# Re-spacing the GpSimd gather stream with grouped delay memsets

A Trainium2 kernel in raw Bass, reviewed for correctness before it was run.

## The reference

~~~python
import numpy as np
import jax
import jax.numpy as jnp
def _softmax(x, axis=-1):
    return jax.nn.softmax(x, axis=axis)
def _gelu(x):
    return jax.nn.gelu(x, approximate=True)
def _silu(x):
    return jax.nn.silu(x)
def _sigmoid(x):
    return jax.nn.sigmoid(x)
def _layernorm(x, axis=-1, eps=1e-05):
    m = jnp.mean(x, axis=axis, keepdims=True)
    v = jnp.var(x, axis=axis, keepdims=True)
    return (x - m) / jnp.sqrt(v + eps)
def _scatter_add(tgt, idx, src, axis=0):
    return tgt.at[idx].add(src)
def _segment_sum(src, seg, n):
    return jax.ops.segment_sum(src, seg, n)
kernel_name = 'mk_dlrm_tower_d1_rec_r8_90793b'
def setup_inputs(seed: int=0):
    np.random.seed(seed)
    _w = jnp.asarray
    def _rec_inputs():
        import jax
        import jax.numpy as jnp
        _tk = jax.random.key(seed)
        dense_ctx = jax.random.normal(jax.random.fold_in(_tk, 190), (1024, 16), jnp.float32)
        ids = jnp.stack([jax.random.randint(jax.random.fold_in(_tk, 200 + f), (1024,), 0, v, jnp.int32) for f, v in enumerate([1250, 12500, 12500, 1250, 125000, 1250, 1000, 12500, 12500, 1250, 12500, 1250, 125000, 125000, 1000, 1000, 12500, 1000, 12500, 1000, 12500, 1000, 1250, 1000, 1250, 1250, 1000, 1000, 1250, 1000, 1000, 1000])], axis=1)
        tbl_0 = 0.05 * jax.random.normal(jax.random.fold_in(_tk, 500 + 0), (1250, 64), jnp.float32)
        tbl_1 = 0.05 * jax.random.normal(jax.random.fold_in(_tk, 500 + 1), (12500, 64), jnp.float32)
        tbl_2 = 0.05 * jax.random.normal(jax.random.fold_in(_tk, 500 + 2), (12500, 64), jnp.float32)
        tbl_3 = 0.05 * jax.random.normal(jax.random.fold_in(_tk, 500 + 3), (1250, 64), jnp.float32)
        tbl_4 = 0.05 * jax.random.normal(jax.random.fold_in(_tk, 500 + 4), (125000, 64), jnp.float32)
        tbl_5 = 0.05 * jax.random.normal(jax.random.fold_in(_tk, 500 + 5), (1250, 64), jnp.float32)
        tbl_6 = 0.05 * jax.random.normal(jax.random.fold_in(_tk, 500 + 6), (1000, 64), jnp.float32)
        tbl_7 = 0.05 * jax.random.normal(jax.random.fold_in(_tk, 500 + 7), (12500, 64), jnp.float32)
        tbl_8 = 0.05 * jax.random.normal(jax.random.fold_in(_tk, 500 + 8), (12500, 64), jnp.float32)
        tbl_9 = 0.05 * jax.random.normal(jax.random.fold_in(_tk, 500 + 9), (1250, 64), jnp.float32)
        tbl_10 = 0.05 * jax.random.normal(jax.random.fold_in(_tk, 500 + 10), (12500, 64), jnp.float32)
        tbl_11 = 0.05 * jax.random.normal(jax.random.fold_in(_tk, 500 + 11), (1250, 64), jnp.float32)
        tbl_12 = 0.05 * jax.random.normal(jax.random.fold_in(_tk, 500 + 12), (125000, 64), jnp.float32)
        tbl_13 = 0.05 * jax.random.normal(jax.random.fold_in(_tk, 500 + 13), (125000, 64), jnp.float32)
        tbl_14 = 0.05 * jax.random.normal(jax.random.fold_in(_tk, 500 + 14), (1000, 64), jnp.float32)
        tbl_15 = 0.05 * jax.random.normal(jax.random.fold_in(_tk, 500 + 15), (1000, 64), jnp.float32)
        tbl_16 = 0.05 * jax.random.normal(jax.random.fold_in(_tk, 500 + 16), (12500, 64), jnp.float32)
        tbl_17 = 0.05 * jax.random.normal(jax.random.fold_in(_tk, 500 + 17), (1000, 64), jnp.float32)
        tbl_18 = 0.05 * jax.random.normal(jax.random.fold_in(_tk, 500 + 18), (12500, 64), jnp.float32)
        tbl_19 = 0.05 * jax.random.normal(jax.random.fold_in(_tk, 500 + 19), (1000, 64), jnp.float32)
        tbl_20 = 0.05 * jax.random.normal(jax.random.fold_in(_tk, 500 + 20), (12500, 64), jnp.float32)
        tbl_21 = 0.05 * jax.random.normal(jax.random.fold_in(_tk, 500 + 21), (1000, 64), jnp.float32)
        tbl_22 = 0.05 * jax.random.normal(jax.random.fold_in(_tk, 500 + 22), (1250, 64), jnp.float32)
        tbl_23 = 0.05 * jax.random.normal(jax.random.fold_in(_tk, 500 + 23), (1000, 64), jnp.float32)
        tbl_24 = 0.05 * jax.random.normal(jax.random.fold_in(_tk, 500 + 24), (1250, 64), jnp.float32)
        tbl_25 = 0.05 * jax.random.normal(jax.random.fold_in(_tk, 500 + 25), (1250, 64), jnp.float32)
        tbl_26 = 0.05 * jax.random.normal(jax.random.fold_in(_tk, 500 + 26), (1000, 64), jnp.float32)
        tbl_27 = 0.05 * jax.random.normal(jax.random.fold_in(_tk, 500 + 27), (1000, 64), jnp.float32)
        tbl_28 = 0.05 * jax.random.normal(jax.random.fold_in(_tk, 500 + 28), (1250, 64), jnp.float32)
        tbl_29 = 0.05 * jax.random.normal(jax.random.fold_in(_tk, 500 + 29), (1000, 64), jnp.float32)
        tbl_30 = 0.05 * jax.random.normal(jax.random.fold_in(_tk, 500 + 30), (1000, 64), jnp.float32)
        tbl_31 = 0.05 * jax.random.normal(jax.random.fold_in(_tk, 500 + 31), (1000, 64), jnp.float32)
        _rk = jax.random.fold_in(_tk, 7)
        W_top1 = 0.0441942 * jax.random.normal(jax.random.fold_in(_tk, 801), (512, 512), jnp.float32)
        W_top2 = 0.0441942 * jax.random.normal(jax.random.fold_in(_tk, 802), (512, 256), jnp.float32)
        W_top3 = 0.0625 * jax.random.normal(jax.random.fold_in(_tk, 803), (256, 1), jnp.float32)
        b_top1 = jnp.zeros((512,), jnp.float32)
        b_top2 = jnp.zeros((256,), jnp.float32)
        return (dense_ctx, ids, tbl_0, tbl_1, tbl_2, tbl_3, tbl_4, tbl_5, tbl_6, tbl_7, tbl_8, tbl_9, tbl_10, tbl_11, tbl_12, tbl_13, tbl_14, tbl_15, tbl_16, tbl_17, tbl_18, tbl_19, tbl_20, tbl_21, tbl_22, tbl_23, tbl_24, tbl_25, tbl_26, tbl_27, tbl_28, tbl_29, tbl_30, tbl_31, W_top1, b_top1, W_top2, b_top2, W_top3)
    dense_ctx, ids, tbl_0, tbl_1, tbl_2, tbl_3, tbl_4, tbl_5, tbl_6, tbl_7, tbl_8, tbl_9, tbl_10, tbl_11, tbl_12, tbl_13, tbl_14, tbl_15, tbl_16, tbl_17, tbl_18, tbl_19, tbl_20, tbl_21, tbl_22, tbl_23, tbl_24, tbl_25, tbl_26, tbl_27, tbl_28, tbl_29, tbl_30, tbl_31, W_top1, b_top1, W_top2, b_top2, W_top3 = _rec_inputs()
    def _L0_rec_setup():
        import jax, jax.numpy as jnp
        import numpy as np
        BATCH = 256
        NUM_FIELDS = 32
        EMBED = 64
        NPAIRS = NUM_FIELDS * (NUM_FIELDS - 1) // 2
        ROW, COL = np.triu_indices(NUM_FIELDS, k=1)
        ROW = jnp.asarray(ROW)
        COL = jnp.asarray(COL)
        key = jax.random.key(seed)
        k1, k2 = jax.random.split(key)
        emb_inputs = jax.random.normal(k1, (BATCH, NUM_FIELDS, EMBED), dtype=jnp.float32)
        fan_in = NPAIRS * EMBED
        fan_out = EMBED * EMBED
        std = float(np.sqrt(2.0 / (fan_in + fan_out)))
        kernel = jax.random.normal(k2, (EMBED, NPAIRS, EMBED), dtype=jnp.float32) * std
        return {'emb_inputs': emb_inputs, 'kernel': kernel}
    _L0_rec_all = _L0_rec_setup()
    _L0_rec_in = {k: v for k, v in _L0_rec_all.items() if k in ('kernel',)}
    del _L0_rec_all
    return {'dense_ctx': dense_ctx, 'ids': ids, 'tbl_0': tbl_0, 'tbl_1': tbl_1, 'tbl_2': tbl_2, 'tbl_3': tbl_3, 'tbl_4': tbl_4, 'tbl_5': tbl_5, 'tbl_6': tbl_6, 'tbl_7': tbl_7, 'tbl_8': tbl_8, 'tbl_9': tbl_9, 'tbl_10': tbl_10, 'tbl_11': tbl_11, 'tbl_12': tbl_12, 'tbl_13': tbl_13, 'tbl_14': tbl_14, 'tbl_15': tbl_15, 'tbl_16': tbl_16, 'tbl_17': tbl_17, 'tbl_18': tbl_18, 'tbl_19': tbl_19, 'tbl_20': tbl_20, 'tbl_21': tbl_21, 'tbl_22': tbl_22, 'tbl_23': tbl_23, 'tbl_24': tbl_24, 'tbl_25': tbl_25, 'tbl_26': tbl_26, 'tbl_27': tbl_27, 'tbl_28': tbl_28, 'tbl_29': tbl_29, 'tbl_30': tbl_30, 'tbl_31': tbl_31, 'W_top1': W_top1, 'b_top1': b_top1, 'W_top2': W_top2, 'b_top2': b_top2, 'W_top3': W_top3, 'L0_rec_kernel': _L0_rec_in['kernel']}
def reference(dense_ctx, ids, tbl_0, tbl_1, tbl_2, tbl_3, tbl_4, tbl_5, tbl_6, tbl_7, tbl_8, tbl_9, tbl_10, tbl_11, tbl_12, tbl_13, tbl_14, tbl_15, tbl_16, tbl_17, tbl_18, tbl_19, tbl_20, tbl_21, tbl_22, tbl_23, tbl_24, tbl_25, tbl_26, tbl_27, tbl_28, tbl_29, tbl_30, tbl_31, W_top1, b_top1, W_top2, b_top2, W_top3, L0_rec_kernel):
    import jax
    import jax.numpy as jnp
    def _L0_rec_ref(emb_inputs, kernel):
        import jax, jax.numpy as jnp
        import numpy as np
        BATCH = 256
        NUM_FIELDS = 32
        EMBED = 64
        NPAIRS = NUM_FIELDS * (NUM_FIELDS - 1) // 2
        ROW, COL = np.triu_indices(NUM_FIELDS, k=1)
        ROW = jnp.asarray(ROW)
        COL = jnp.asarray(COL)
        p = emb_inputs[:, ROW]
        q = emb_inputs[:, COL]
        kp = jnp.einsum('bpj,ipj->bpi', p, kernel)
        outputs = jnp.sum(kp * q, axis=-1)
        return outputs[:, None, :]
    e = jnp.stack([tbl_0[ids[:, 0]], tbl_1[ids[:, 1]], tbl_2[ids[:, 2]], tbl_3[ids[:, 3]], tbl_4[ids[:, 4]], tbl_5[ids[:, 5]], tbl_6[ids[:, 6]], tbl_7[ids[:, 7]], tbl_8[ids[:, 8]], tbl_9[ids[:, 9]], tbl_10[ids[:, 10]], tbl_11[ids[:, 11]], tbl_12[ids[:, 12]], tbl_13[ids[:, 13]], tbl_14[ids[:, 14]], tbl_15[ids[:, 15]], tbl_16[ids[:, 16]], tbl_17[ids[:, 17]], tbl_18[ids[:, 18]], tbl_19[ids[:, 19]], tbl_20[ids[:, 20]], tbl_21[ids[:, 21]], tbl_22[ids[:, 22]], tbl_23[ids[:, 23]], tbl_24[ids[:, 24]], tbl_25[ids[:, 25]], tbl_26[ids[:, 26]], tbl_27[ids[:, 27]], tbl_28[ids[:, 28]], tbl_29[ids[:, 29]], tbl_30[ids[:, 30]], tbl_31[ids[:, 31]]], axis=1)
    z = _L0_rec_ref(e, L0_rec_kernel)
    z = z.reshape(z.shape[0], -1)
    h = jnp.concatenate([z, dense_ctx], axis=1)
    h = jnp.maximum(h @ W_top1 + b_top1, 0.0)
    h = jnp.maximum(h @ W_top2 + b_top2, 0.0)
    y = h @ W_top3
    return y
_drawn_inputs = setup_inputs
def setup_inputs(seed=0):
    import zlib
    import numpy as np
    out = dict(_drawn_inputs(seed))
    spreads = {'b_top1': (0.0, 0.1), 'b_top2': (0.0, 0.1)}
    factors = {'tbl_0': 8.0,
     'tbl_1': 8.0,
     'tbl_2': 8.0,
     'tbl_3': 8.0,
     'tbl_4': 8.0,
     'tbl_5': 8.0,
     'tbl_6': 8.0,
     'tbl_7': 8.0,
     'tbl_8': 8.0,
     'tbl_9': 8.0,
     'tbl_10': 8.0,
     'tbl_11': 8.0,
     'tbl_12': 8.0,
     'tbl_13': 8.0,
     'tbl_14': 8.0,
     'tbl_15': 8.0,
     'tbl_16': 8.0,
     'tbl_17': 8.0,
     'tbl_18': 8.0,
     'tbl_19': 8.0,
     'tbl_20': 8.0,
     'tbl_21': 8.0,
     'tbl_22': 8.0,
     'tbl_23': 8.0,
     'tbl_24': 8.0,
     'tbl_25': 8.0,
     'tbl_26': 8.0,
     'tbl_27': 8.0,
     'tbl_28': 8.0,
     'tbl_29': 8.0,
     'tbl_30': 8.0,
     'tbl_31': 8.0,
     'L0_rec_kernel': 8.0}
    for name, (base, spread) in spreads.items():
        noise = np.random.default_rng([zlib.crc32(name.encode()), seed]).standard_normal(out[name].shape)
        drawn = base * np.exp(spread * noise) if base else spread * noise
        out[name] = jnp.asarray(drawn.astype(out[name].dtype))
    for name, factor in factors.items():
        out[name] = (out[name] * factor).astype(out[name].dtype)
    return out
~~~

## The kernel before

This version passed the check below.

~~~python
import numpy as np
import concourse.bass as bass
from concourse import mybir
from contextlib import ExitStack
BATCH, FIELDS, EMBED, DENSE = 1024, 32, 64, 16
PAIRS = FIELDS * (FIELDS - 1) // 2
HID1, HID2 = 512, 256
P = 128
TILES = FIELDS // 2
SIZE = 256
BLOCKS = BATCH // SIZE
SUBS = SIZE // P
K_ORDER = []
for tile in range(TILES):
    K_ORDER += [((tile, s), (tile, s + 1)) for s in range(0, tile - 1, 2)]
    if tile % 4 == 3:
        K_ORDER.append(((tile - 2, tile - 3), (tile, tile - 1)))
    if tile % 8 == 7:
        K_ORDER.append((tile, None))
NK = len(K_ORDER)
IN_PASSES = [((tile, 0), (tile, 1)) for tile in range(2, TILES)]
DOUBLES = [double for double in K_ORDER if double not in IN_PASSES]
ND = len(DOUBLES)
QUADS = ND // 2
SLOTS = 16
ZGROUPS, ZROWS = 2, 4
NP = len(IN_PASSES) // 2 * SUBS
SUMS = 16
assert NK == 62 and ND == 48 and QUADS == 24 and NP == 14 and len(IN_PASSES) * 8 + DENSE == P
def k_of(d):
    return K_ORDER.index(DOUBLES[d])
def self_tile(tile, bank, half, side):
    return tile - 7 + 4 * side + 2 * bank + half
def z_row(d, bank, half, side):
    q, first = divmod(d, 2)
    column_tile = 32 * (2 * first + bank)
    return (side, column_tile + 2 * q + half) if q < SLOTS else (2, column_tile + 16 * side + 2 * (q - SLOTS) + half)
def pass_row(tile, bank, field):
    return 8 * (tile - 2) + 4 * bank + field
def tile_of(d):
    return DOUBLES[d][0] if DOUBLES[d][1] is None else DOUBLES[d][1][0]
def pass_of(j):
    return 2 + 2 * (j // SUBS), j % SUBS
URING, PRING, CRING, RING, LANES = 3, 8, 3, 8, 8
BURST = 4
def quads_behind(n):
    return range(max(0, n // 2 - 3), n // 2 - 1) if n % BURST == BURST - 1 else range(0)
LOOKED_UP = BLOCKS * TILES
SMALL, CHUNKS = 1000, 8
PART = SMALL // CHUNKS
BY_VECTOR = 6
BY_SCALAR = CHUNKS - BY_VECTOR
SPLIT = ((0, 112), (112, PART))
FIELD_AT = list(range(FIELDS))
for here, there in ((4, 14), (5, 15), (7, 17), (8, 19), (9, 21)):
    FIELD_AT[here], FIELD_AT[there] = there, here
FRONT = (2, 3, 0, 1, 4)
BY_PRODUCT = tuple(m for m, tile in enumerate(FRONT) if tile >= 2)
PRODUCTS, FIRST_SMALL = len(BY_PRODUCT), 4
def tile_at(m):
    b, tile = divmod(m, TILES)
    return b, FRONT[tile] if b == 0 and tile < len(FRONT) else tile
IN_Z_PS = BY_PRODUCT[1:]
def copied_first(m):
    return max([n + 1 for n in range(m) if (n in IN_Z_PS) == (m in IN_Z_PS)], default=0) if m < len(FRONT) else m
def rows_needed(b, tile):
    return b * TILES + max(FRONT.index(t) if b == 0 and t in FRONT else t for t in range(tile + 1)) + 1
def lane_count(m):
    return 32 * SUBS * (m // LANES + (m % LANES not in BY_PRODUCT))
AHEAD = 30
SPACED = 12
def pieces_in_front(m):
    return max(0, (4 * m - AHEAD) * (ND + NP) // (4 * TILES))
K_FIRST = [min(d for d, double in enumerate(K_ORDER) if (double[1] or double)[0] == tile) for tile in range(2, TILES)] + [NK]
K_AFTER_TILE = [max(0, tile - 3) for tile in range(2, TILES)]
START, GATHER, LANDING = 3.2, 1.25, 2.35
PIECE, QUAD, TURN, TRANSPOSE, COPY, FOLD, FILL, PRODUCT, COMPARE = 0.87, 0.87, 0.17, 0.33, 0.55, 0.5, 0.23, 3.5, 3.8
class Plan:
    def __init__(self):
        self.order, self.before, self.behind, self.quads, self.sums, self.folded = [], [], [], [], [], []
        self.fill = [0] * LOOKED_UP
        self.now, self.copied, self.issued, self.there, self.done, self.here = 5.6, 0, START, [], [], []
        self.open, self.passes, self.summed, self.folds, self.doubles, self.through, self.marks = [], 0, [], 0, 0, [0], [(0, 0, 0)]
        while self.doubles < BLOCKS * ND:
            self.step()
        while self.open:
            self.add_sums(SUMS, 0)
    def landed(self, m):
        while len(self.there) <= m:
            n = len(self.there)
            if n in BY_PRODUCT:
                self.there.append(6.0 + COMPARE * (tile_at(n)[1] - 1) - PRODUCT)
                continue
            self.issued = max(self.issued, self.done[n - RING] if n >= RING else 0, self.through[pieces_in_front(n)]) + 2 * SUBS * GATHER
            self.there.append(self.issued - GATHER + LANDING)
        return self.there[m]
    def count(self):
        m = len(self.done)
        return 2 if m >= TILES and m % 2 == 0 else 1
    def next_there(self):
        return self.landed(len(self.done) + self.count() - 1)
    def left(self):
        n = self.doubles
        while n < BLOCKS * ND and rows_needed(n // ND, tile_of(n % ND)) <= len(self.done):
            n += 1
        return n - self.doubles
    def pass_there(self):
        b, j = divmod(self.passes, NP)
        return b < BLOCKS and len(self.open) < CRING and rows_needed(b, pass_of(j)[0] + 1) <= len(self.done)
    def transpose(self, into):
        m, count = len(self.done), self.count()
        if self.next_there() > self.now:
            if m < len(FRONT) and m not in BY_PRODUCT:
                self.fill[m] = int(0.8 * (self.next_there() - self.now) / FILL)
            self.now = self.next_there()
        into.append((m, count))
        if m in BY_PRODUCT:
            self.now = max(self.now + PRODUCT, 6.0 + COMPARE * (tile_at(m)[1] - 1))
        else:
            self.now += TURN + TRANSPOSE * count
        self.done += [self.now] * count
        self.copied = self.now + COPY
    def step(self):
        left, more = self.left(), len(self.done) < LOOKED_UP
        if more and (left == 0 or left == 1 and len(self.done) < TILES):
            if self.next_there() > self.now and self.pass_there():
                self.add_pass()
                return
            self.transpose(self.here)
            if left == 0:
                if self.left() and self.pass_there():
                    self.add_pass()
                if len(self.done) < TILES or not self.left():
                    return
        self.add_double()
    def append(self, what):
        self.order.append(what)
        self.before.append(self.here)
        self.here = []
        self.behind.append([])
        self.quads.append(range(0))
        self.sums.append([])
        self.folded.append(None)
        self.now += PIECE
        self.through.append(self.now + PIECE)
        self.mark()
        self.add_sums(6 if len(self.open) == CRING or self.doubles >= (BLOCKS - 1) * ND else 4, 2)
    def mark(self, quads=0):
        self.marks.append((self.now, len(self.order), quads or self.marks[-1][2]))
    def in_front(self, m, part):
        first, last = (next(mark[0] for mark in self.marks if mark[1] == n * (ND + NP)) for n in (1, BLOCKS))
        due = first + (last - first) / (4 * (LOOKED_UP - TILES)) * (4 * (m - TILES) - AHEAD + part)
        return max(mark for mark in self.marks if mark[0] <= max(0, due))
    def add_double(self):
        n = self.doubles
        b, d = divmod(n, ND)
        if self.left() and rows_needed(b, tile_of(d)) == len(self.done):
            self.now = max(self.now, self.copied)
        self.append((b, d, None))
        self.doubles += 1
        if n % BURST == BURST - 1:
            if self.pass_there():
                self.add_pass()
            if self.pass_there() and len(self.open) < 2:
                self.add_pass()
            if len(self.done) < LOOKED_UP and self.next_there() <= self.now - 1.5:
                self.transpose(self.behind[-1])
            self.quads[-1] = quads_behind(n)
            self.now += TURN
            for quad in self.quads[-1]:
                self.now += QUAD
                self.mark(quad + 1)
            self.now += TURN
            if self.summed and len(self.order) > self.summed[0] + 3:
                self.summed.pop(0)
                self.folded[-1] = self.folds
                self.folds += 1
                self.now += FOLD
    def add_pass(self):
        b, j = divmod(self.passes, NP)
        self.append((b, None, j))
        self.open.append([len(self.order) - 1, b, j, 0])
        self.passes += 1
    def add_sums(self, count, distance):
        while count > 0 and self.open and self.open[0][0] <= len(self.order) - 1 - distance:
            n, b, j, first = self.open[0]
            end = min(SUMS, first + count)
            count -= end - first
            self.sums[-1].append((b, j, first, end))
            self.open[0][3] = end
            if end == SUMS:
                self.open.pop(0)
                if j == NP - 1:
                    self.summed.append(len(self.order))
PLAN = Plan()
AT = {what: n for n, what in enumerate(PLAN.order)}
PIECES = len(PLAN.order)
SELFS = [(b, d) for b, d, _ in PLAN.order if d is not None and DOUBLES[d][1] is None]
assert PIECES == len(AT) == BLOCKS * (ND + NP) and PLAN.folds == BLOCKS
def tower(nc, ids, first_ids, tables, kern, dense, w1, b1, w2, b2, w3, out):
    f32, f32r, u32 = mybir.dt.float32, mybir.dt.float32r, mybir.dt.uint32
    ALU, ACT = mybir.AluOpType, mybir.ActivationFunctionType
    with ExitStack() as ctx:
        def sb(name, shape, dt=f32):
            return ctx.enter_context(nc.sbuf_tensor(name, shape, dt))
        def pb(name, shape):
            return ctx.enter_context(nc.psum_tensor(name, shape, f32))
        def sem(name):
            return ctx.enter_context(nc.semaphore(name))
        k_sb = sb("k_sb", [P, NK, 2, P])
        rows = sb("rows", [P, TILES, BATCH])
        nat = sb("nat", [P, RING, SUBS, P])
        nat01 = sb("nat01", [P, 2, SUBS, 2, P])
        prod = sb("prod", [P, PRING, 2, 2, SIZE])
        with nc.sbuf_tensor("id_row", [1, 2 * SIZE * PRODUCTS], f32r) as id_row, nc.sbuf_tensor("one_row", [1, PART], f32r) as one_row:
            pass
        pass_prod = sb("pass_prod", [P, CRING, 2, 2, SIZE])
        z_nat = sb("z_nat", [P, 2, SUBS, P])
        zT = sb("zT", [P, ZROWS, BATCH])
        by_self = sb("by_self", [P, 2, 2, SIZE])
        w3_sb = sb("w3_sb", [P, HID2 // P])
        b1_sb = sb("b1_sb", [P, HID1 // P])
        b2_sb = sb("b2_sb", [P, HID2 // P])
        y_sb = sb("y_sb", [P, BATCH // 4])
        ids_sb = sb("ids_sb", [P, BATCH // P * FIELDS], u32)
        ident = sb("ident", [P, P])
        row_number = sb("row_number", [P, CHUNKS])
        sel = sb("sel", [P, 62])
        zeros = sb("zeros", [P, P])
        w1_sb, w2_sb = rows[:, :, 0:P], rows[:, 0:HID1 * HID2 // P // P, P:2 * P]
        def cols_of(b):
            return slice(b * SIZE, (b + 1) * SIZE)
        k_flat = k_sb.rearrange("p d s n -> p (d s n)")
        small = [rows[0:PART, n, 2 * SIZE:] for n in range(4)]
        ones = [rows[0:PART, 4 + n, 2 * SIZE:] for n in range(12)] + [zT[0:PART, n, 2 * SIZE:] for n in range(4)]
        for t in range(2, PRODUCTS):
            spare = k_flat[0:PART, (NK - 20 * (t - 1)) * 2 * P:(NK - 20 * (t - 2)) * 2 * P].rearrange("p (x n) -> p x n", n=2 * SIZE)
            small += [spare[:, CHUNKS + h] for h in range(2)]
            ones += [spare[:, c] for c in range(CHUNKS)]
        small = [table.rearrange("p (c n) -> p c n", c=CHUNKS) for table in small]
        one_line = prod.rearrange("p r b s n -> p (r b s n)")[0:1]
        small_ids = one_line[:, 0:2 * SIZE * PRODUCTS].bitcast(u32)
        id_numbers = prod.rearrange("p r b s n -> p (r b s n)")[0:PART, 20 * SIZE:20 * SIZE + 2 * SIZE * PRODUCTS].rearrange("p (t n) -> p t n", t=PRODUCTS)
        one_line = one_line[:, 8 * SIZE:8 * SIZE + PART]
        def h1T(g, cols):
            return k_flat[:, g * BATCH + cols.start:g * BATCH + cols.stop]
        def h2T(g, cols):
            return k_flat[:, (4 + g) * BATCH + cols.start:(4 + g) * BATCH + cols.stop]
        u_ps = pb("u_ps", [P, URING, 2, 2, SIZE])
        t_ps = pb("t_ps", [P, 2, SUBS, P])
        z_ps = pb("z_ps", [P, 2, SIZE])
        id_ps = [u_ps[0:PART, URING - 1, n].rearrange("p h n -> p (h n)") for n in range(2)]
        u_flat = u_ps.rearrange("p r h s n -> p (r h) (s n)")
        def h_ps(n):
            return u_flat[:, n % 6, :]
        zeros_there = sem("zeros_there")
        ids_in, ident_zero, ident_ready = sem("ids_in"), sem("ident_zero"), sem("ident_ready")
        row_number_ready, ones_ready = sem("row_number_ready"), sem("ones_ready")
        distance_ready, ones_by_act = sem("distance_ready"), sem("ones_by_act")
        small_ids_in, small_table_in = sem("small_ids_in"), [sem(f"small_table_in{t}") for t in range(PRODUCTS)]
        one_line_ready, one_row_ready, ids_copied, id_row_ready, ids_spread = sem("one_line_ready"), sem("one_row_ready"), sem("ids_copied"), sem("id_row_ready"), sem("ids_spread")
        sel_zero, sel_ready = sem("sel_zero"), sem("sel_ready")
        gathered = [sem(f"gathered{s}") for s in range(LANES)]
        transposed, rows_ready, by_self_in = sem("transposed"), sem("rows_ready"), sem("by_self_in")
        k_in = [sem(f"k_in{n}") for n in range(TILES)]
        u_ready, prod_ready, summed, z_out = sem("u_ready"), sem("prod_ready"), sem("summed"), sem("z_out")
        z_zero, pass_summed, z_transposed, zT_out = sem("z_zero"), sem("pass_summed"), sem("z_transposed"), sem("zT_out")
        dense_in = [sem(f"dense_in{b}") for b in range(BLOCKS)]
        w1_in, w2_in, small_in = sem("w1_in"), sem("w2_in"), sem("small_in")
        h1_ps_ready, h1_ready, h2_ps_ready, h2_ready = sem("h1_ps_ready"), sem("h1_ready"), sem("h2_ps_ready"), sem("h2_ready")
        y_ps_ready, y_ready, stored = sem("y_ps_ready"), sem("y_ready"), sem("stored")
        def nat_of(m, s):
            b, tile = tile_at(m)
            return nat01[:, b % 2, s, tile, :] if tile < 2 else nat[:, m % RING, s, :]
        block_done = [max(AT[b, ND - 1, None], AT[b, None, NP - 1]) + 1 for b in range(BLOCKS)]
        block = ctx.enter_context(nc.Block())
        @block.gpsimd
        def _(pool):
            nc.gpsimd.memset(ident[:], 0.0).then_inc(ident_zero, 1)
            pool.wait_ge(ident_zero, 1)
            nc.gpsimd.affine_select(out=ident[:], in_=ident[:], compare_op=ALU.not_equal, fill=1.0, base=0,
                                    pattern=[[-1, P]], channel_multiplier=1).then_inc(ident_ready, 1)
            nc.gpsimd.iota(row_number[:], [[1, CHUNKS]], base=0, channel_multiplier=CHUNKS,
                           allow_small_or_imprecise_dtypes=True).then_inc(row_number_ready, 1)
            pool.wait_ge(ids_in, 16)
            for m in range(LOOKED_UP):
                if m in BY_PRODUCT:
                    continue
                b, tile = tile_at(m)
                if m >= LANES:
                    pool.wait_ge(transposed, m - LANES + 1)
                if tile == 0 and b >= 2:
                    pool.wait_ge(prod_ready, AT[b - 2, None, NP - 1] + 1)
                for n in range(SUBS):
                    for h in range(2):
                        _, pieces, quads = PLAN.in_front(m, 2 * n + h)
                        if pieces:
                            pool.wait_ge(u_ready, pieces)
                        if quads:
                            pool.wait_ge(summed, quads)
                        if m >= SPACED:
                            nc.gpsimd.memset(zeros[:], 0.0).then_inc(zeros_there, 1)
                            pool.wait_ge(zeros_there, 4 * (m - SPACED) + 2 * n + h + 1)
                        f = 2 * tile + h
                        col = (b * SUBS + n) * FIELDS + f
                        pool.indirect_dma_start(
                            nat_of(m, n)[:, h * EMBED:(h + 1) * EMBED], None, tables[f],
                            bass.IndirectOffsetOnAxis(ids_sb[:, col:col + 1], 0)).then_inc(gathered[m % LANES], 16)
            for m in range(LOOKED_UP - LANES, LOOKED_UP):
                pool.wait_ge(gathered[m % LANES], lane_count(m))
        @block.sync
        def _(sp):
            sp.dma_start(ids_sb[:], ids).then_inc(ids_in, 16)
            sp.dma_start(small_ids, first_ids).then_inc(small_ids_in, 16)
            def small_load(t):
                for h in range(2):
                    table = tables[FIRST_SMALL + 2 * t + h].rearrange("(p c) n -> p c n", c=CHUNKS)
                    for first, end in SPLIT:
                        sp.dma_start(small[2 * t + h][first:end], table[first:end]).then_inc(small_table_in[t], 16)
            for t in range(PRODUCTS):
                small_load(t)
            def by_self_load(n):
                b, d = SELFS[n]
                tile = DOUBLES[d][0]
                sp.wait_ge(rows_ready, b * TILES + tile + 1)
                if n > 0:
                    sp.wait_ge(prod_ready, AT[SELFS[n - 1] + (None,)] + 1)
                for bank in range(2):
                    for half in range(2):
                        t = self_tile(tile, bank, half, 0)
                        sp.dma_start(by_self[EMBED * half:EMBED * (half + 1), :, bank, :],
                                     rows[EMBED * (1 - bank):EMBED * (2 - bank), t:t + 5:4, cols_of(b)]).then_inc(by_self_in, 16)
            def dense_load(b):
                sp.dma_start(z_nat[:, b % 2, :, P - DENSE:P], dense[:, b * SUBS:(b + 1) * SUBS, :]).then_inc(dense_in[b], 16)
            for n, (first, end) in enumerate(zip(K_FIRST, K_FIRST[1:])):
                if K_AFTER_TILE[n] == 8:
                    by_self_load(0)
                if n == 0:
                    sp.wait_ge(gathered[FRONT.index(0)], lane_count(FRONT.index(0)))
                if K_AFTER_TILE[n]:
                    sp.wait_ge(transposed, K_AFTER_TILE[n])
                sp.dma_start(k_sb[:, first:end], kern[:, first:end]).then_inc(k_in[n + 2], 16)
            sp.dma_start(w3_sb[:], w3).then_inc(small_in, 16)
            sp.dma_start(b1_sb[:], b1).then_inc(small_in, 16)
            sp.dma_start(b2_sb[:], b2).then_inc(small_in, 16)
            sp.wait_ge(z_zero, 1)
            dense_load(0)
            dense_load(1)
            by_self_load(1)
            sp.wait_ge(prod_ready, block_done[0])
            sp.dma_start(w1_sb, w1).then_inc(w1_in, 16)
            sp.dma_start(w2_sb, w2).then_inc(w2_in, 16)
            for b in range(1, BLOCKS):
                by_self_load(2 * b)
                if b + 1 < BLOCKS:
                    sp.wait_ge(z_transposed, b)
                    dense_load(b + 1)
                by_self_load(2 * b + 1)
            sp.wait_ge(y_ready, 1)
            sp.dma_start(out.rearrange("o (k n) -> (o k) n", k=4), y_sb[0:P:32, :]).then_inc(stored, 16)
            sp.wait_ge(stored, 16)
        @block.scalar
        def _(act):
            def rows_out(m, count):
                b, tile = tile_at(m)
                act.wait_ge(transposed, m + count)
                if m in IN_Z_PS:
                    nc.scalar.activation(rows[:, tile, cols_of(b)], z_ps[:, 0], ACT.Copy).then_inc(rows_ready, 1)
                else:
                    nc.scalar.activation(rows[:, tile:tile + count, cols_of(b)],
                                         t_ps[:, 0:count].rearrange("p t n c -> p t (n c)"), ACT.Copy).then_inc(rows_ready, count)
            def add_along(b, j, first, end):
                tile, s = pass_of(j)
                if first == 0:
                    act.wait_ge(prod_ready, AT[b, None, j] + 1)
                for x in range(first, end):
                    bank, t, field = x // 8, x // 4 % 2, x % 4
                    row = pass_row(tile + t, bank, field)
                    of = pass_prod[:, (b * NP + j) % CRING, bank, t, field * EMBED:(field + 1) * EMBED]
                    op = nc.scalar.activation(of, of, ACT.Copy, accum_out=z_nat[:, b % 2, s, row:row + 1])
                if end == SUMS:
                    op.then_inc(pass_summed, 1)
            def z_evacuate(b, g):
                act.wait_ge(summed, b * QUADS + min(QUADS, (g + 1) * SLOTS))
                if g == 0:
                    nc.scalar.activation(zT[:, 0:2, cols_of(b)], z_ps[:], ACT.Copy).then_inc(z_out, 1)
                else:
                    nc.scalar.activation(zT[:, 2, cols_of(b)], z_ps[:, 0, :], ACT.Copy).then_inc(z_out, 1)
            def zT_evacuate(b):
                act.wait_ge(z_transposed, b + 1)
                nc.scalar.activation(zT[:, ZROWS - 1, cols_of(b)], t_ps[:, 0].rearrange("p n c -> p (n c)"), ACT.Copy).then_inc(zT_out, 1)
            act.wait_ge(ident_ready, 1)
            nc.scalar.activation(y_sb[:, 0:1], ident[:, 0:1], ACT.Copy)
            for t in range(PRODUCTS):
                act.wait_ge(ids_spread, t + 1)
                nc.scalar.activation(id_numbers[:, t], id_ps[t % 2], ACT.Copy).then_inc(ids_copied, 1)
            def make_ones(t):
                for c in range(BY_VECTOR, CHUNKS):
                    nc.scalar.activation(ones[t * CHUNKS + c], id_numbers[:, t], ACT.Abs, scale=-1.0, bias=row_number[0:PART, c:c + 1]).then_inc(distance_ready, 1)
                for c in range(BY_VECTOR, CHUNKS):
                    act.wait_ge(distance_ready, t * BY_SCALAR + c - BY_VECTOR + 1)
                    nc.scalar.activation(ones[t * CHUNKS + c], ones[t * CHUNKS + c], ACT.Relu, scale=-1.0, bias=1.0).then_inc(ones_by_act, 1)
            act.wait_ge(row_number_ready, 1)
            act.wait_ge(ids_copied, PRODUCTS)
            for t in range(2):
                make_ones(t)
            for n, (b, d, j) in enumerate(PLAN.order):
                for m, count in PLAN.before[n]:
                    if m == len(FRONT):
                        act.wait_ge(z_zero, 1)
                    rows_out(m, count)
                    if m in BY_PRODUCT[:-2]:
                        make_ones(BY_PRODUCT.index(m) + 2)
                for which in PLAN.sums[n]:
                    add_along(*which)
                for m, count in PLAN.behind[n]:
                    rows_out(m, count)
                for q in PLAN.quads[n]:
                    if q % QUADS in (SLOTS - 1, QUADS - 1):
                        z_evacuate(q // QUADS, q % QUADS // SLOTS)
                if PLAN.folded[n] is not None:
                    zT_evacuate(PLAN.folded[n])
            z_evacuate(BLOCKS - 1, ZGROUPS - 1)
            act.wait_ge(small_in, 48)
            def h1_out(n):
                m, cols = n % 4, slice(n // 4 * 512, (n // 4 + 1) * 512)
                act.wait_ge(h1_ps_ready, n + 1)
                nc.scalar.activation(h1T(m, cols), h_ps(n), ACT.Relu, bias=b1_sb[:, m:m + 1]).then_inc(h1_ready, 1)
            for n in range(8):
                h1_out(n)
            for n in range(4):
                m, cols = n % 2, slice(n // 2 * 512, (n // 2 + 1) * 512)
                act.wait_ge(h2_ps_ready, n + 1)
                nc.scalar.activation(h2T(m, cols), h_ps(8 + n), ACT.Relu, bias=b2_sb[:, m:m + 1]).then_inc(h2_ready, 1)
            act.wait_ge(y_ps_ready, 1)
            nc.scalar.activation(y_sb[0:97, :], h_ps(12)[0:97, 0:(BATCH // 4)], ACT.Copy).then_inc(y_ready, 1)
        @block.vector
        def _(dve):
            nc.vector.memset(one_line, 1.0).then_inc(one_line_ready, 1)
            nc.vector.memset(sel[:], 0.0).then_inc(sel_zero, 1)
            nc.vector.memset(z_nat[:], 0.0).then_inc(z_zero, 1)
            dve.wait_ge(one_line_ready, 1)
            nc.vector.tensor_copy(one_row[:], one_line).then_inc(one_row_ready, 1)
            dve.wait_ge(sel_zero, 1)
            nc.vector.memset(sel[0:EMBED, 30:31], 1.0).then_inc(sel_ready, 1)
            nc.vector.memset(sel[EMBED:P, 31:32], 1.0).then_inc(sel_ready, 1)
            dve.wait_ge(small_ids_in, 16)
            for t in range(PRODUCTS):
                part = slice(2 * SIZE * t, 2 * SIZE * (t + 1))
                nc.vector.tensor_copy(id_row[:, part], small_ids[:, part]).then_inc(id_row_ready, 1)
            dve.wait_ge(row_number_ready, 1)
            for n in range(PRODUCTS * CHUNKS):
                t, c = divmod(n, CHUNKS)
                if c >= BY_VECTOR:
                    continue
                dve.wait_ge(ids_copied, t + 1)
                for h in range(2):
                    half = slice(SIZE * h, SIZE * (h + 1))
                    nc.vector.tensor_scalar(ones[n][:, half], id_numbers[:, t, half], row_number[0:PART, c:c + 1], None, ALU.is_equal).then_inc(ones_ready, 1)
            def multiply_double(n, b, d):
                u, a = u_ps[:, n % URING], b * ND + d
                to = prod[:, a % PRING]
                dve.wait_ge(u_ready, n + 1)
                if a >= PRING:
                    dve.wait_ge(summed, (a - PRING) // 2 + 1)
                one, two = DOUBLES[d]
                if two is not None:
                    by = rows[:, one[1]:two[1] + 1:two[1] - one[1], cols_of(b)]
                    nc.vector.tensor_tensor(to, u, by.unsqueeze(1).to_broadcast([P, 2, 2, SIZE]), ALU.mult).then_inc(prod_ready, 1)
                else:
                    dve.wait_ge(by_self_in, 64 * (SELFS.index((b, d)) + 1))
                    nc.vector.tensor_tensor(to, u, by_self.rearrange("p s b n -> p b s n"), ALU.mult).then_inc(prod_ready, 1)
            def multiply_pass(n, b, j):
                u, k = u_ps[:, n % URING], b * NP + j
                dve.wait_ge(u_ready, n + 1)
                if k >= CRING:
                    dve.wait_ge(pass_summed, k - CRING + 1)
                by = nat01[:, b % 2, pass_of(j)[1]].rearrange("p t n -> p (t n)").unsqueeze(1).unsqueeze(1)
                nc.vector.tensor_tensor(pass_prod[:, k % CRING], u, by.to_broadcast([P, 2, 2, SIZE]), ALU.mult).then_inc(prod_ready, 1)
            for n, (b, d, j) in enumerate(PLAN.order):
                if d is not None:
                    multiply_double(n, b, d)
                else:
                    multiply_pass(n, b, j)
        @block.tensor
        def _(pe):
            def fill(n, count):
                if count and n >= URING:
                    pe.wait_ge(prod_ready, n - URING + 1)
                for _ in range(count):
                    nc.tensor.matmul(u_ps[:, n % URING, 0, 0, 0:P], ident[:], ident[:], start=True, stop=True)
            def transpose(m, count, folds):
                for t in range(m, m + count):
                    pe.wait_ge(gathered[t % LANES], lane_count(t))
                pe.wait_ge(rows_ready, copied_first(m))
                if folds:
                    pe.wait_ge(zT_out, folds)
                for t in range(count):
                    for s in range(SUBS):
                        op = nc.tensor.transpose(t_ps[:, t, s, :], nat_of(m + t, s), ident[:])
                op.then_inc(transposed, count)
            def spread_ids(t):
                pe.wait_ge(id_row_ready, t + 1)
                if t >= 2:
                    pe.wait_ge(ids_copied, t - 1)
                nc.tensor.matmul(id_ps[t % 2], one_row[:], id_row[:, 2 * SIZE * t:2 * SIZE * (t + 1)], start=True, stop=True).then_inc(ids_spread, 1)
            def look_up(m):
                t = tile_at(m)[1] - 2
                place = z_ps[:, 0] if m in IN_Z_PS else t_ps[:, 0].rearrange("p s n -> p (s n)")
                pe.wait_ge(small_table_in[t], 16 * len(SPLIT) * 2)
                if copied_first(m):
                    pe.wait_ge(rows_ready, copied_first(m))
                for c in range(CHUNKS):
                    for h in range(2):
                        if c < BY_VECTOR:
                            pe.wait_ge(ones_ready, 2 * (t * BY_VECTOR + c) + h + 1)
                        else:
                            pe.wait_ge(ones_by_act, t * BY_SCALAR + c - BY_VECTOR + 1)
                        op = nc.tensor.matmul(place[EMBED * h:EMBED * (h + 1)], small[2 * t + h][:, c],
                                              ones[t * CHUNKS + c][:, SIZE * h:SIZE * (h + 1)], start=c == 0, stop=c == CHUNKS - 1)
                op.then_inc(transposed, 1)
            def fold(b, tiles):
                pe.wait_ge(pass_summed, (b + 1) * NP)
                pe.wait_ge(dense_in[b], 16)
                pe.wait_ge(rows_ready, tiles)
                if b > 0:
                    pe.wait_ge(zT_out, b)
                for s in range(SUBS):
                    op = nc.tensor.transpose(t_ps[:, 0, s, :], z_nat[:, b % 2, s, :], ident[:])
                op.then_inc(z_transposed, 1)
            def interact(n, b, d):
                if n >= URING:
                    pe.wait_ge(prod_ready, n - URING + 1)
                pe.wait_ge(rows_ready, rows_needed(b, tile_of(d)))
                for side in range(2):
                    u = u_ps[:, n % URING, :, side, :]
                    if DOUBLES[d][1] is not None:
                        tile = DOUBLES[d][side][0]
                        for h in range(2):
                            part = slice(EMBED * h, EMBED * (h + 1))
                            op = nc.tensor.matmul(u[:, h, :], k_sb[part, k_of(d), side, :], rows[part, tile, cols_of(b)], start=True, stop=True)
                    else:
                        for turn in range(2):
                            for h in range(2):
                                half = turn ^ h
                                tile = self_tile(DOUBLES[d][0], h, half, side)
                                part, into = slice(EMBED * h, EMBED * (h + 1)), slice(EMBED * half, EMBED * (half + 1))
                                op = nc.tensor.matmul(u[into, h, :], k_sb[part, k_of(d), side, into],
                                                      rows[part, tile, cols_of(b)], start=True, stop=True)
                op.then_inc(u_ready, 1)
            def interact_pass(n, b, j):
                first, s = pass_of(j)
                at = b * SIZE + s * P
                if n >= URING:
                    pe.wait_ge(prod_ready, n - URING + 1)
                pe.wait_ge(rows_ready, rows_needed(b, first + 1))
                for t in range(2):
                    k = K_ORDER.index(((first + t, 0), (first + t, 1)))
                    for h in range(2):
                        part = slice(EMBED * h, EMBED * (h + 1))
                        op = nc.tensor.matmul(u_ps[:, n % URING, h, t, :], rows[part, first + t, at:at + P],
                                              k_sb[part, k].rearrange("p s n -> p (s n)"), start=True, stop=True)
                op.then_inc(u_ready, 1)
            def add_up(quad):
                b, q = divmod(quad, QUADS)
                g, slot = divmod(q, SLOTS)
                if slot == 0 and (b, g) != (0, 0):
                    pe.wait_ge(z_out, b * ZGROUPS + g)
                pe.wait_ge(prod_ready, AT[b, 2 * q + 1, None] + 1)
                a, last = 2 * quad, slot == SLOTS - 1 or q == QUADS - 1
                if g == 0:
                    for k in range(4):
                        op = nc.tensor.matmul(z_ps[32 * k:32 * k + 32, :, :], sel[:, 30 - 2 * slot:62 - 2 * slot],
                                              prod[:, (a + k // 2) % PRING, k % 2], start=slot == 0, stop=last)
                else:
                    for side in range(2):
                        row = 16 * side + 2 * slot
                        for k in range(4):
                            op = nc.tensor.matmul(z_ps[32 * k:32 * k + 32, 0, :], sel[:, 30 - row:62 - row],
                                                  prod[:, (a + k // 2) % PRING, k % 2, side], start=slot == side == 0, stop=last and side == 1)
                op.then_inc(summed, 1)
            pe.wait_ge(ident_ready, 1)
            pe.wait_ge(one_row_ready, 1)
            fill(0, 4)
            for t in range(PRODUCTS):
                spread_ids(t)
            pe.wait_ge(sel_ready, 2)
            k_here, tiles, folds = 1, 0, 0
            for n, (b, d, j) in enumerate(PLAN.order):
                for m, count in PLAN.before[n]:
                    fill(n, PLAN.fill[m])
                    if m in BY_PRODUCT:
                        look_up(m)
                    else:
                        transpose(m, count, folds)
                    tiles += count
                needed = tile_of(d) if d is not None else pass_of(j)[0] + 1
                while k_here < needed:
                    k_here += 1
                    pe.wait_ge(k_in[k_here], 16)
                if d is not None:
                    interact(n, b, d)
                else:
                    interact_pass(n, b, j)
                for m, count in PLAN.behind[n]:
                    transpose(m, count, folds)
                    tiles += count
                for quad in PLAN.quads[n]:
                    add_up(quad)
                if PLAN.folded[n] is not None:
                    fold(PLAN.folded[n], tiles)
                    folds += 1
            for quad in range(BLOCKS * QUADS - BURST // 2, BLOCKS * QUADS):
                add_up(quad)
            def h1_product(n):
                m, cols = n % 4, slice(n // 4 * 512, (n // 4 + 1) * 512)
                for r in range(ZROWS):
                    op = nc.tensor.matmul(h_ps(n), w1_sb[:, r * (HID1 // P) + m, :], zT[:, r, cols], start=r == 0, stop=r == ZROWS - 1)
                op.then_inc(h1_ps_ready, 1)
            pe.wait_ge(w1_in, 16)
            pe.wait_ge(z_out, (BLOCKS - 2) * ZGROUPS)
            pe.wait_ge(zT_out, BLOCKS - 2)
            pe.wait_ge(prod_ready, PIECES)
            for n in range(4):
                h1_product(n)
            pe.wait_ge(z_out, BLOCKS * ZGROUPS)
            pe.wait_ge(zT_out, BLOCKS)
            for n in range(4, 8):
                if n >= 6:
                    pe.wait_ge(h1_ready, n - 5)
                h1_product(n)
            pe.wait_ge(w2_in, 16)
            for n in range(4):
                m, cols = n % 2, slice(n // 2 * 512, (n // 2 + 1) * 512)
                pe.wait_ge(h1_ready, max(4 * (n // 2 + 1), n + 3))
                for g in range(HID1 // P):
                    op = nc.tensor.matmul(h_ps(8 + n), w2_sb[:, g * (HID2 // P) + m, :], h1T(g, cols), start=g == 0, stop=g == HID1 // P - 1)
                op.then_inc(h2_ps_ready, 1)
            pe.wait_ge(small_in, 48)
            for g in range(HID2 // P):
                for k in range(4):
                    if k % 2 == 0:
                        pe.wait_ge(h2_ready, k + g + 1)
                    op = nc.tensor.matmul(h_ps(12)[32 * k:32 * k + 1, 0:(BATCH // 4)], w3_sb[:, g:g + 1], h2T(g, slice(k * (BATCH // 4), (k + 1) * (BATCH // 4))),
                                          start=g == 0, stop=g == HID2 // P - 1)
            op.then_inc(y_ps_ready, 1)
def kernel(**inputs):
    import concourse.bacc as bacc
    from concourse.bass_utils import run_bass_kernel_spmd
    nc = bacc.Bacc("TRN2", target_bir_lowering=False, num_devices=1)
    arrays = {}
    def dram(name, a):
        a = np.ascontiguousarray(a)
        arrays[name] = a
        return nc.dram_tensor(name, a.shape, mybir.dt.from_np(a.dtype), kind="ExternalInput").ap()
    k_in = np.asarray(inputs["L0_rec_kernel"])
    w1_in = np.asarray(inputs["W_top1"])
    first = [r * (2 * FIELDS - r - 1) // 2 - r - 1 for r in range(FIELDS)]
    k_rows = np.zeros((2, EMBED, NK, 2, 2, EMBED), k_in.dtype)
    w1_rows = np.zeros((ZROWS, P, HID1), w1_in.dtype)
    for k, double in enumerate(K_ORDER):
        for side in range(2):
            for bank in range(2):
                for half in range(2):
                    if double[1] is not None:
                        tile, s = double[side]
                        moves, other = FIELD_AT[2 * tile + bank], FIELD_AT[2 * s + half]
                    else:
                        t = self_tile(double[0], bank, half, side)
                        moves, other = FIELD_AT[2 * t + bank], FIELD_AT[2 * t + 1 - bank]
                    pair = first[min(moves, other)] + max(moves, other)
                    k_rows[bank, :, k, side, half] = k_in[:, pair] if moves > other else k_in[:, pair].T
                    if double in DOUBLES:
                        w1_rows[z_row(DOUBLES.index(double), bank, half, side)] = w1_in[pair]
                    else:
                        w1_rows[ZROWS - 1, pass_row(tile, bank, 2 * s + half)] = w1_in[pair]
    w1_rows[ZROWS - 1, P - DENSE:P] = w1_in[PAIRS:]
    ids = np.asarray(inputs["ids"])[:, FIELD_AT]
    first_ids = ids[0:SIZE, FIRST_SMALL:FIRST_SMALL + 2 * PRODUCTS].T.reshape(1, -1).view(np.uint32)
    ids = ids.reshape(BATCH // P, P, FIELDS).transpose(1, 0, 2).reshape(P, -1).view(np.uint32)
    args = [dram("ids", ids), dram("first_ids", first_ids), [dram(f"tbl_{f}", np.asarray(inputs[f"tbl_{f}"])) for f in FIELD_AT],
            dram("kern", k_rows.reshape(P, NK, 2, P)), dram("dense", np.asarray(inputs["dense_ctx"]).reshape(BATCH // P, P, DENSE).transpose(1, 0, 2)),
            dram("w1", w1_rows.transpose(1, 0, 2).reshape(P, -1, P)), dram("b1", np.asarray(inputs["b_top1"]).reshape(-1, P).T),
            dram("w2", np.asarray(inputs["W_top2"]).reshape(-1, P, HID2).transpose(1, 0, 2).reshape(P, -1, P)),
            dram("b2", np.asarray(inputs["b_top2"]).reshape(-1, P).T),
            dram("w3", np.asarray(inputs["W_top3"]).reshape(-1, P).T)]
    out = nc.dram_tensor("out", (1, BATCH), mybir.dt.float32, kind="ExternalOutput").ap()
    tower(nc, *args, out)
    r = run_bass_kernel_spmd(nc, [arrays], core_ids=[0])
    return r.results[0]["out"].reshape(BATCH, 1)
~~~

## The change

The GpSimd queue issues four indirect gathers per looked-up tile, and from tile `SPACED` onward it spreads them out with dummy memsets of a scratch tile, `zeros`. The change groups the delay: one longer pause of three memsets in front of each pair of gathers (`h == 0`), where there was one memset and one wait in front of every gather. The semaphore `zeros_there` now counts pauses, so it rises twice per tile and its wait value is rescaled to match. The values computed by the kernel should not change.

~~~diff
--- before.py
+++ after.py
@@ -297,11 +297,13 @@
                         if pieces:
                             pool.wait_ge(u_ready, pieces)
                         if quads:
                             pool.wait_ge(summed, quads)
-                        if m >= SPACED:
-                            nc.gpsimd.memset(zeros[:], 0.0).then_inc(zeros_there, 1)
-                            pool.wait_ge(zeros_there, 4 * (m - SPACED) + 2 * n + h + 1)
+                        if m >= SPACED and h == 0:
+                            for _ in range(3):
+                                op = nc.gpsimd.memset(zeros[:], 0.0)
+                            op.then_inc(zeros_there, 1)
+                            pool.wait_ge(zeros_there, 2 * (m - SPACED) + n + 1)
                         f = 2 * tile + h
                         col = (b * SUBS + n) * FIELDS + f
                         pool.indirect_dma_start(
                             nat_of(m, n)[:, h * EMBED:(h + 1) * EMBED], None, tables[f],
~~~

## The check

The check is the build for the chip, then a run in the instruction-level simulator with its race detector on. The run must end, and the outputs must be finite and agree with the reference within bounds. The ways it can end:

A. it passes
B. a data race: two accesses to the same memory (SBUF, PSUM or DRAM) that nothing orders, a PSUM bank conflict among them
C. a semaphore race: a wait that different increments can meet, or an increment or clear that is not ordered with a wait and can change what the wait sees
D. deadlock or hang: instructions wait on each other for ever, whether the build finds the cycle, the simulator stops, or the run times out
E. NaN or inf turns up in an output or on the way
F. wrong values: finite, but they differ from the reference by more than the check allows
G. a read of memory that was never written or still holds another tile's data, or an access out of bounds
H. the build refuses the kernel: no space, an operand or instruction that the hardware rules do not allow, or a check of the builder such as low-precision accumulation
I. the chip stops the program with an error

## The review, before the run

Only the GpSimd stream changes, and only three things in it: the writes to `zeros`, the counting on `zeros_there`, and the timing of the gathers.

**Semaphore count.** The guard is `m >= SPACED and h == 0`, so each `m` gives two pauses, one per `n`. Only the last of the three memsets carries `op.then_inc(zeros_there, 1)`. At tile `m` and sub-tile `n`, the increments issued so far number 2·(m−12)+n+1, which is exactly the wait.
- For m=12 the values are 1 and 2; for m=13 they are 3 and 4; for m=63 they end at 104.
- The `continue` for `BY_PRODUCT` skips only m = 0, 1 and 4, all below 12, so no pause is lost.
- No other engine uses `zeros_there`. There is no deadlock and no double meaning of a count here.

**Other waits in the loop.** `u_ready` and `summed` are still waited on for every `(n, h)`, with the unchanged `PLAN.in_front(m, 2 * n + h)`. `transposed` still guards the `nat` ring: m−8 must be transposed before slot `m % RING` is refilled. The `prod_ready` guard for `nat01` at `b >= 2` is also unchanged. The second gather of a pair now starts sooner after the first, but it writes a different 64-column half.

**Gather completion.** Four gathers of 16 per tile give 64, and `lane_count` steps by `32 * SUBS` = 64. Lane `m % LANES` is reused only after `transposed` has passed m−8. Removing the pause at `h == 1` cannot let one tile's count stand in for another's.

**PSUM.** GpSimd touches no PSUM. The guards on `t_ps`, `z_ps` and `u_ps` are semaphores, not timing, so a moved gather opens no bank conflict.

**Space, shapes, dtypes.** No allocation is added. The memset operand is the same f32 `[P, P]` tile. Nothing reads `zeros`, so its contents cannot reach the output, and NaN or wrong values are not plausible.

**The scratch tile.** This is the place that deserves the least trust:

`for _ in range(3): op = nc.gpsimd.memset(zeros[:], 0.0)`

All three instructions write the same 128×128 tile. The old form followed each memset with `pool.wait_ge(zeros_there, ...)`, which both delayed the gather and ordered each write behind the previous one.

Now the first and second memsets increment nothing, and no wait stands between the three. The final wait separates one triple from the next, if completion in order is granted. It does not separate the writes inside a triple, and there are 104 such triples.

The Trainium skill's GPSIMD Engine Reference says that consecutive Pool instructions are not a barrier: completion gates whatever waits on the semaphore and does not hold back the next instruction. Its measured hazard is a read of partitions that another core wrote. Here each Q7 core rewrites its own sixteen partitions with the same zeros, so the bytes are harmless on silicon. A detector that asks for an ordering edge between overlapping writes will still report a write-after-write.

The kernel gives evidence on how such pairs are treated. VectorE clears `sel`, then spends a dedicated semaphore, `dve.wait_ge(sel_zero, 1)`, before two more memsets into the same tile. ScalarE waits on its own `ids_copied` and `distance_ready`. GpSimd waits on `ident_zero` before rewriting `ident`.

The only back-to-back unsynchronised overwrites in the passing version are TensorE matmuls in `fill`, where issue order into PSUM is the normal accumulation rule. No passing line shows that unsynchronised overwrites on GpSimd are accepted.

What remains open is whether same-engine, same-partition writes count as ordered by program order. If they do, the version passes, since nothing else has changed. A wait after each memset, or disjoint slices of the scratch tile, would remove the question.

Chances: A 41%, B 54%, C 1%, D 1%, E 0%, F 1%, G 1%, H 1%, I 0%.

Forecast: B

## The result

The version failed with a data race.

~~~text
RaceCondition: Single-core race (core 0)
WRITE(zeros) without proper synchronization with prior op WRITE(zeros) which is Pool instruction #45, but this WRITE is only synchronized with Pool instructions through #8.
Prior Instruction I-197 :  PL Memset wait:S[summed]>=2 out=[dt.float32@zeros_set:[[128, 128], [1, 128]]] mode=Const constant=0 
Current Instruction I-198 :  PL Memset out=[dt.float32@zeros_set:[[128, 128], [1, 128]]] mode=Const constant=0 
~~~

## The repair

A later version passed the same check. Against the failing version:

~~~diff
--- before.py
+++ after.py
@@ -299,10 +299,9 @@
                         if quads:
                             pool.wait_ge(summed, quads)
                         if m >= SPACED and h == 0:
-                            for _ in range(3):
-                                op = nc.gpsimd.memset(zeros[:], 0.0)
-                            op.then_inc(zeros_there, 1)
-                            pool.wait_ge(zeros_there, 2 * (m - SPACED) + n + 1)
+                            for turn in range(2):
+                                nc.gpsimd.memset(zeros[:], 0.0).then_inc(zeros_there, 1)
+                                pool.wait_ge(zeros_there, 4 * (m - SPACED) + 2 * n + turn + 1)
                         f = 2 * tile + h
                         col = (b * SUBS + n) * FIELDS + f
                         pool.indirect_dma_start(
~~~

## Why

The fault is in the three lines that make up one pause:

`for _ in range(3):`
`op = nc.gpsimd.memset(zeros[:], 0.0)`
`op.then_inc(zeros_there, 1)`

Every trip of that loop writes the whole of `zeros`, all 128 partitions and 128 columns. The increment stands outside the loop, so it is attached only to the third memset. The first and second increment nothing, and the only wait, `pool.wait_ge(zeros_there, 2 * (m - SPACED) + n + 1)`, comes after all three. Inside a triple, nothing states that one write has finished before the next begins.

The message shows such a pair. I-197 and I-198 are Pool memsets of the same [128, 128] region. I-197 carries `wait:S[summed]>=2`. In the code, `pool.wait_ge(summed, quads)` stands just in front of the loop, so it falls on the first memset of a triple, and I-198 with no wait is the second. The tool says that the second write is synchronized with Pool instructions only "through #8", while the prior write is #45. Being later in the same queue was therefore not taken as an ordering.

The version before the change had one memset, one increment and one wait per gather. Each write of `zeros` was followed by a wait on its own completion count, so the next write always came behind it. That version passed. The change kept a wait per group and dropped the waits between the writes of a group.

The repair puts the increment and the wait inside the loop:

`nc.gpsimd.memset(zeros[:], 0.0).then_inc(zeros_there, 1)`
`pool.wait_ge(zeros_there, 4 * (m - SPACED) + 2 * n + turn + 1)`

Each memset now raises the count, and the queue waits for that count before the next memset. The numbers agree. With two pauses per tile and two memsets per pause there are four increments per tile. At m = 12 the waits are 1, 2, 3 and 4; at m = 63 the last is 4·51 + 2 + 1 + 1 = 208, and 52 tiles give 208 increments. The wait value had to change because the number of increments did. Keeping the old formula would, from the second memset on, have waited for counts that earlier memsets supply.

This is a real ordering, not a way of hiding the pair from the detector: each write is behind the completed previous one.

Going from three memsets to two is a change in the length of the pause and does not remove the race. Two memsets with an increment only on the second would leave the first pair unordered in the same way (not run). Three memsets with an increment and a wait after each, and the count rescaled to six per tile, should also pass (not run). The guard `h == 0` is in both the failing and the repaired version, so pausing once per pair of gathers is not in itself what failed. The gathers and the other waits are unchanged.

I-197 is the first memset of the first triple, at m = 12 and n = 0: after any finished triple, the wait on `zeros_there` would have synchronized Pool through that triple's third memset, well past #8. The evidence does not settle which instruction #8 is, nor whether the detector would grant that the third memset's increment covers the first two.

## On a chip

Harm to the output is not expected, because the code writes the same zeros each time and nothing reads `zeros`. The Trainium skill's GPSIMD Engine Reference says each core works on its own sixteen partitions in order, and its measured hazard is a read of partitions that another core wrote, which this is not. No run on a chip is shown, so this is an inference from that page and the code.

## The review in hindsight

The forecast was right. The deciding step was the remark that "the first and second memsets increment nothing, and no wait stands between the three", joined with the distinction between bytes that are harmless and an ordering edge that is missing.

Two supports were weaker than stated. The review says the only back-to-back unsynchronised overwrites in the passing version are the matmuls in `fill`, under "the normal accumulation rule". Each of those has `start=True`, so they overwrite rather than accumulate, and chains such as `h1_product`, which do accumulate, also write one PSUM region repeatedly with no wait between.

Of the quoted waits, `ident_zero`, `ids_copied` and `distance_ready` guard a read of what was just written. Only `dve.wait_ge(sel_zero, 1)` stands between pure writes on one engine. It was the closest parallel in the kernel to the removed wait, and none of the others proves the point alone.

## What to carry to other kernels

When a change batches instructions that used to carry an increment and a wait each, list the writes that now sit between two waits and check whether any two cover the same bytes. In this check, two GpSimd memsets of the same bytes with no wait between them were reported even though they write equal values that nobody reads; being in the same queue did not count. The GPSIMD Engine Reference likewise says that consecutive Pool instructions are no barrier between cores. When increments per trip change, recount the wait formula from the first trip to the last.
